# A change to a kernel

A Trainium2 kernel in Tile for eight cores. Each change is traced through the code before it is run; then its result is given, and at the end why.

## The inputs

From the reference program:

~~~python
kernel_name = 'mk_early_fusion_d1_tok_img768_r4_a2e494'
~~~

The reference program's inputs, by name, type and shape, before any split over the cores:

~~~text
x: bfloat16 [64, 1, 96, 96]
txt: bfloat16 [64, 128, 192]
L0_tok_W: bfloat16 [192, 256]
L0_attn_ln_g: bfloat16 [192]
L0_attn_ln_b: bfloat16 [192]
L0_attn_W_qkv: bfloat16 [192, 576]
L0_attn_b_qkv: bfloat16 [576]
L0_attn_qn_g: bfloat16 [16]
L0_attn_qn_b: bfloat16 [16]
L0_attn_kn_g: bfloat16 [16]
L0_attn_kn_b: bfloat16 [16]
L0_attn_W_proj: bfloat16 [192, 192]
L0_attn_b_proj: bfloat16 [192]
L0_ffn_gumbel_weights: bfloat16 [3]
L0_ffn_n1l_g: bfloat16 [192]
L0_ffn_n1l_b: bfloat16 [192]
L0_ffn_n1s_g: bfloat16 [192]
L0_ffn_n1s_b: bfloat16 [192]
L0_ffn_w_qkv: bfloat16 [192, 576]
L0_ffn_w_proj: bfloat16 [192, 192]
L0_ffn_b_proj: bfloat16 [192]
L0_ffn_n2l_g: bfloat16 [192]
L0_ffn_n2l_b: bfloat16 [192]
L0_ffn_n2s_g: bfloat16 [192]
L0_ffn_n2s_b: bfloat16 [192]
L0_ffn_w_fc1: bfloat16 [192, 768]
L0_ffn_b_fc1: bfloat16 [768]
L0_ffn_w_fc2: bfloat16 [768, 192]
L0_ffn_b_fc2: bfloat16 [192]
~~~

## The kernel

This version passes the check below.

~~~python
from concourse import act_sets, bass, mybir
from concourse.kernels.custom_comms.operand import DstId, remote_transfer
from concourse.libnrt import PhysicalAddress, get_dma_mask_from_physical, logical_to_physical_core_id
from concourse.masks import make_identity
F32 = mybir.dt.float32
BF = mybir.dt.bfloat16
ACTF = mybir.ActivationFunctionType
ALU = mybir.AluOpType
AX = mybir.AxisListType
EPS = 1e-5
DEN_LIMIT = 2.0 ** 62
LN_LIMIT = 42.9
LAG_LN = 2
LAG_DEN = 4
LAG_QH = 0
N_ARMS = 256
SEND_ENGINES = 8
TPARTS = (((0, 128, 0),), ((0, 128, 164),), ((0, 64, 128), (64, 100, 292)))
STAGGER = 7
PREP_AT = 8
MLP_LAG = 0
LN_EXP_SET = [a.name for a in act_sets.SETS].index("natural_log_exp_and_others")
VEC = ["attn_ln_g", "attn_ln_b", "ffn_n1s_g", "ffn_n1s_b", "ffn_n1l_g", "ffn_n1l_b",
       "ffn_n2s_g", "ffn_n2s_b", "ffn_n2l_g", "ffn_n2l_b"]
VI = {n: i for i, n in enumerate(VEC)}
def input_shard_spec():
    return {}
def kernel(tc, ins, outs):
    nc = tc.nc
    W = lambda n: ins["L0_" + n]
    out_d = outs[0]
    pid = nc.sync.partition_id()
    pid_act = nc.scalar.partition_id()
    import contextlib
    from itertools import chain
    def every_other(g):
        for r in g:
            yield r
            yield r
    es = contextlib.ExitStack()
    with es:
        cp = es.enter_context(tc.sbuf_pool(name="const", bufs=1))
        wp = es.enter_context(tc.sbuf_pool(name="work", bufs=2))
        pS = es.enter_context(tc.psum_pool(name="ps", bufs=2))
        pQ = es.enter_context(tc.psum_pool(name="pq", bufs=2))
        pM = es.enter_context(tc.psum_pool(name="pm", bufs=2))
        dp = es.enter_context(tc.tile_pool(name="dram", bufs=2, space=bass.MemoryType.DRAM))
        def c(shape, dt, name):
            return cp.tile(shape, dt, name=name)
        def ps_s(dt=F32):
            return pS.tile([128, 2, 512], dt, name="s", tag="s")
        def ps_o():
            return pM.tile([128, 512], F32, name="o", tag="m")
        def ps_q(shape, dt=F32):
            return pQ.tile(shape, dt, name="q", tag="q")
        def ps_m(shape, dt=F32):
            return pM.tile(shape, dt, name="m", tag="m")
        nc.scalar.add_instruction(mybir.InstLoadActFuncSet(
            name=nc.get_next_instruction_name(), engine=mybir.EngineType.Activation, act_func_set_id=LN_EXP_SET))
        ident = c([128, 128], BF, "ident")
        make_identity(nc, ident[:])
        ximt = [wp.tile([128, 4352], BF, name="xe", tag="xe", bufs=4) for _ in range(2)]
        xim = [z[:, 0:2304].rearrange("p (n w) -> p n w", n=24) for z in ximt]
        txt = [c([128, 2, 192], BF, f"txt{p}") for p in range(4)]
        h0s = [c([128, 192], F32, f"h0_{p}") for p in range(4)]
        for t in h0s:
            nc.vector.memset(t[:], 0.0)
        def load_img(i, n_act=0):
            for jj in range(8):
                eng, r = (nc.sync, pid) if jj < 8 - n_act else (nc.scalar, pid_act)
                src = ins["x"][bass.ds(r * 4 + (32 if i == 0 else 0), 4)].rearrange("b c (nh i) w -> i (b c nh) w", i=16)
                eng.dma_start(out=xim[i][16 * jj:16 * jj + 16, :, 0:89], in_=src[:, :, jj:jj + 89])
        def load_txt(p):
            off = 32 + 2 * p if p < 2 else 2 * (p - 2)
            src = ins["txt"][bass.ds(pid * 4 + off, 2)].rearrange("b (i t) c -> (b i) (t c)", t=2)
            nc.sync.dma_start(out=txt[p].rearrange("p t c -> p (t c)"), in_=src)
        raws = wp.tile([128, 4352], BF, name="xe", tag="xe", bufs=4)
        wt_raw = raws[:, 0:512].rearrange("p (k n) -> p k n", k=2)
        wq1_raw = raws[:, 512:1664].rearrange("p (k n) -> p k n", k=2)
        wq2_raw = raws[:, 1664:2816].rearrange("p (k n) -> p k n", k=2)
        w1_raw = raws[:, 2816:4352].rearrange("p (k n) -> p k n", k=2)
        vrow = c([16, 192], BF, "vrow")
        brow = ximt[0][:, 2304:2880]
        load_txt(0)
        nc.scalar.dma_start(out=wt_raw[:, 0], in_=W("tok_W")[0:128, :])
        nc.scalar.dma_start(out=wt_raw[0:64, 1], in_=W("tok_W")[128:192, :])
        for n in VEC[:2]:
            nc.scalar.dma_start(out=vrow[VI[n]:VI[n] + 1, :], in_=W(n)[:].unsqueeze(0))
        nc.scalar.dma_start(out=wq1_raw[:, 0], in_=W("attn_W_qkv")[0:128, :])
        nc.scalar.dma_start(out=wq1_raw[0:64, 1], in_=W("attn_W_qkv")[128:192, :])
        nc.scalar.dma_start(out=brow[64:65, :], in_=W("attn_b_qkv")[:].unsqueeze(0))
        load_img(0, 2)
        qkg = c([16, 3], BF, "qkg")
        for i, n in enumerate(["attn_qn_g", "attn_qn_b", "attn_kn_g"]):
            nc.sync.dma_start(out=qkg[:, i:i + 1], in_=W(n)[:].unsqueeze(1))
        for n in VEC[2:]:
            nc.sync.dma_start(out=vrow[VI[n]:VI[n] + 1, :], in_=W(n)[:].unsqueeze(0))
        load_txt(1)
        wp1_raw = c([65, 3, 192], BF, "wp1_raw")
        nc.vector.memset(wp1_raw[64:65, 1:3, :], 0.0)
        nc.gpsimd.dma_start(out=wp1_raw[64:65, 0, :], in_=W("attn_b_proj")[:].unsqueeze(0))
        nc.gpsimd.dma_start(out=wp1_raw[0:64], in_=W("attn_W_proj")[:, :].rearrange("(j p) c -> p j c", p=64))
        nc.gpsimd.dma_start(out=wq2_raw[:, 0], in_=W("ffn_w_qkv")[0:128, :])
        nc.gpsimd.dma_start(out=wq2_raw[0:64, 1], in_=W("ffn_w_qkv")[128:192, :])
        gum = c([128, 3], BF, "gum")
        nc.gpsimd.dma_start(out=gum[:], in_=W("ffn_gumbel_weights")[:].partition_broadcast(128))
        biasr = c([1, 192], BF, "biasr")
        nc.sync.dma_start(out=biasr[:], in_=W("ffn_b_fc2")[:].unsqueeze(0))
        load_img(1)
        load_txt(2)
        load_txt(3)
        wp2_raw = c([65, 3, 192], BF, "wp2_raw")
        nc.vector.memset(wp2_raw[64:65, 1:3, :], 0.0)
        nc.sync.dma_start(out=wp2_raw[64:65, 0, :], in_=W("ffn_b_proj")[:].unsqueeze(0))
        nc.sync.dma_start(out=wp2_raw[0:64], in_=W("ffn_w_proj")[:, :].rearrange("(j p) c -> p j c", p=64))
        nc.sync.dma_start(out=w1_raw[:, 0], in_=W("ffn_w_fc1")[0:128, :])
        nc.sync.dma_start(out=w1_raw[0:64, 1], in_=W("ffn_w_fc1")[128:192, :])
        w2_raw = c([128, 6, 192], BF, "w2_raw")
        nc.sync.dma_start(out=w2_raw[:], in_=W("ffn_w_fc2")[:, :].rearrange("(k p) c -> p k c", p=128))
        b1row = c([6, 128], BF, "b1row")
        nc.sync.dma_start(out=b1row[:], in_=W("ffn_b_fc1")[:].rearrange("(k p) -> k p", p=128))
        epsb = c([128, 1], F32, "epsb")
        nc.vector.memset(epsb[:], EPS)
        ones = c([128, 128], BF, "ones")
        nc.vector.memset(ones[:], 1.0)
        qh = [c([128, 24, 32], BF, f"qh{i}") for i in range(4)]
        for t in qh:
            nc.vector.memset(t[:], 0.0)
        Vt = [c([128, 4, 12, 32], BF, f"V{p}") for p in range(4)]
        for t in Vt:
            nc.vector.memset(t[:, 0:2, :, 16:32], 0.0)
            nc.vector.memset(t[:, 2:4], 0.0)
            nc.vector.memset(t[:, 0:2, 0, 16:17], 1.0)
            nc.vector.memset(t[0:36, 2, 0, 16:17], 1.0)
            nc.vector.memset(t[64:100, 3, 0, 16:17], 1.0)
        OH = c([128, 6, 32], BF, "OH")
        nc.gpsimd.memset(OH[:], 0.0)
        nc.gpsimd.memset(OH[:, 0, 6:32], 1.0)
        for r in range(6):
            nc.gpsimd.memset(OH[:, r, r:r + 1], 1.0)
        OHT = c([128, 3, 32], BF, "OHT")
        nc.gpsimd.memset(OHT[:], 0.0)
        for j in range(3):
            nc.gpsimd.memset(OHT[0:36, j, j:j + 1], 1.0)
            nc.gpsimd.memset(OHT[64:100, j, j + 3:j + 4], 1.0)
        perm = c([65, 128], BF, "perm")
        nc.vector.memset(perm[:], 0.0)
        nc.vector.tensor_copy(perm[0:64].rearrange("p (g d) -> p g d", g=4)[:, :, 0:16],
                              ident[0:64, 0:64].rearrange("p (g d) -> p g d", g=4))
        nc.vector.memset(perm[64:65, 16:17], 1.0)
        rep = c([16, 128], BF, "rep")
        nc.vector.memset(rep[:], 0.0)
        for g in range(4):
            nc.vector.tensor_copy(rep[:, 32 * g:32 * g + 16], ident[0:16, 0:16])
        osb = [c([128, 3, 192], BF, f"osb{p}") for p in range(4)]
        for t in osb:
            nc.gpsimd.memset(t[:, 2, :], 0.0)
        wT = c([128, 2, 192], BF, "wT")
        wt_p = c([128, 2, 256], BF, "wt_p")
        for z, n in ((0, 128), (1, 64)):
            for k in range(2):
                nc.vector.tensor_copy(wt_p[0:n, z, 128 * k:128 * k + 128].rearrange("o (j i) -> o j i", j=8),
                                      wt_raw[0:n, z, :].rearrange("o (i k j) -> o k j i", k=2, j=8)[:, k])
        for k in range(2):
            t = ps_m([128, 192], BF)
            nc.tensor.transpose(t[:, 0:128], wt_p[:, 0, 128 * k:128 * k + 128], ident[:])
            nc.tensor.transpose(t[:, 128:192], wt_p[0:64, 1, 128 * k:128 * k + 128], ident[0:64, 0:64])
            nc.vector.tensor_copy(wT[:, k, :], t[:])
        vcol = c([128, 2, 10], BF, "vcol")
        vcf = c([128, 2, 10], F32, "vcf")
        def vec_cols(n0, n1):
            t = ps_m([128, 2, 16], BF)
            n = n1
            nc.tensor.transpose(t[:, 0, 0:n], vrow[0:n, 0:128], ident[0:n, 0:n])
            nc.tensor.transpose(t[0:64, 1, 0:n], vrow[0:n, 128:192], ident[0:n, 0:n])
            for d in (vcol, vcf):
                nc.vector.tensor_copy(d[:, 0, n0:n1], t[:, 0, n0:n1])
                nc.vector.tensor_copy(d[0:64, 1, n0:n1], t[0:64, 1, n0:n1])
        vec_cols(0, 2)
        WA = c([128, 2, 576], BF, "WA")
        wg = [wp.tile([128, 3, 192], F32, name="x2", tag="x2", bufs=3).rearrange("p a b -> p (a b)") for _ in range(2)]
        nc.vector.memset(wg[1][64:128, :], 0.0)
        nc.scalar.activation(wg[0], wq1_raw[:, 0, :], ACTF.Identity, scale=vcf[:, 0, 0:1])
        nc.scalar.activation(wg[1][0:64, :], wq1_raw[0:64, 1, :], ACTF.Identity, scale=vcf[0:64, 1, 0:1])
        bps = ps_s()
        for n0, n1, b in ((0, 512, 0), (512, 576, 1)):
            nc.tensor.matmul(bps[64:65, b, 0:n1 - n0], lhsT=vcol[:, 0, 1:2], rhs=wq1_raw[:, 0, n0:n1], start=True, stop=False)
            nc.tensor.matmul(bps[64:65, b, 0:n1 - n0], lhsT=vcol[0:64, 1, 1:2], rhs=wq1_raw[0:64, 1, n0:n1], start=False, stop=True)
        nc.vector.tensor_tensor(wg[1][64:65, 0:512], bps[64:65, 0, :], brow[64:65, 0:512], ALU.add)
        nc.vector.tensor_tensor(wg[1][64:65, 512:576], bps[64:65, 1, 0:64], brow[64:65, 512:576], ALU.add)
        cmean = c([128, 2, 24], F32, "cmean")
        for k in range(2):
            wgv = wg[k][:, 0:384].rearrange("p (h d) -> p h d", d=16)
            nc.vector.tensor_reduce(cmean[:, k], wgv, axis=AX.X, op=ALU.add)
            nc.vector.tensor_scalar(cmean[:, k], cmean[:, k], 1.0 / 16, None, op0=ALU.mult)
            nc.vector.tensor_tensor(WA[:, k, 0:384].rearrange("p (h d) -> p h d", d=16), wgv,
                                    cmean[:, k, :].unsqueeze(2).to_broadcast([128, 24, 16]), ALU.subtract)
            nc.scalar.copy(WA[:, k, 384:576], wg[k][:, 384:576])
        qk_ps = ps_m([128, 4])
        nc.tensor.matmul(qk_ps[:, 0:3], lhsT=rep[:], rhs=qkg[:], start=True, stop=True)
        qaff = c([128, 5], F32, "qaff")
        nc.vector.tensor_copy(qaff[:, 0:3], qk_ps[:, 0:3])
        nc.vector.tensor_scalar(qaff[:, 3:5], qaff[:, 0:2], qaff[:, 2:3], 0.25, op0=ALU.mult, op1=ALU.mult)
        def proj_w(raw, dst):
            t = ps_s()
            nc.tensor.matmul(t[:, 0, 0:384], lhsT=perm[:], rhs=raw[:, 0:2, :].rearrange("p j c -> p (j c)"), start=True, stop=True)
            nc.tensor.matmul(t[:, 1, 0:192], lhsT=perm[:], rhs=raw[:, 2, :], start=True, stop=True)
            nc.scalar.copy(dst[:, 0:2, :].rearrange("p j c -> p (j c)"), t[:, 0, 0:384])
            nc.scalar.copy(dst[:, 2, :], t[:, 1, 0:192])
        Wp1 = c([128, 3, 192], BF, "Wp1")
        xh_i = [0]
        lnb = c([128, 2], F32, "lnb")
        nc.vector.memset(lnb[:, 0:1], EPS * EPS)
        nc.vector.memset(lnb[:, 1:2], EPS)
        def rstd_of(mv, double, nm):
            l = wp.tile([128, 3], F32, name="l" + nm, tag="l" + nm)
            r = wp.tile([128, 3], F32, name="r" + nm, tag="r" + nm, bufs=4)
            i = 0 if double else 1
            nc.scalar.activation(l[:], mv[:, :, 1], ACTF.Ln, bias=lnb[:, i:i + 1], scale=(1.0 + EPS) if double else 1.0)
            nc.scalar.activation(r[:], l[:], ACTF.Exp, scale=-0.5)
            return r
        def rstd_newton(mv):
            i32 = mybir.dt.int32
            v = wp.tile([128, 3], F32, name="nv", tag="ls", bufs=2)
            y = wp.tile([128, 3], F32, name="ny", tag="rs", bufs=4)
            t = wp.tile([128, 3], F32, name="nt", tag="ls1", bufs=2)
            nc.vector.tensor_scalar(v[:], mv[:, :, 1], EPS, None, op0=ALU.add)
            nc.vector.tensor_scalar(t[:].bitcast(i32), v[:].bitcast(i32), 1, None, op0=ALU.logical_shift_right)
            nc.vector.tensor_scalar(y[:].bitcast(i32), t[:].bitcast(i32), -1.0, float(0x5F3759DF), op0=ALU.mult, op1=ALU.add)
            nc.vector.tensor_scalar(v[:], v[:], -0.5, None, op0=ALU.mult)
            for _ in range(3):
                nc.vector.tensor_tensor(t[:], y[:], y[:], ALU.mult)
                nc.vector.tensor_tensor(t[:], t[:], v[:], ALU.mult)
                nc.vector.scalar_tensor_tensor(y[:], t[:], 1.5, y[:], op0=ALU.add, op1=ALU.mult)
            return y
        def layernorm(srcs, xT, x2, double, by_image=True, late=0):
            mv = wp.tile([128, 3, 2], F32, name="mv", tag="mv", bufs=4)
            st = wp.tile([128, 3, 6], F32, name="st", tag="st", bufs=4)
            for t in range(3):
                nc.vector.bn_stats(st[:, t, :], srcs[t])
            for t in range(3):
                nc.vector.bn_aggr(mv[:, t, :], st[:, t, :])
            nm = wp.tile([128, 3], F32, name="nm", tag="nm", bufs=4)
            nc.vector.tensor_scalar(nm[:], mv[:, :, 0], -1.0, None, op0=ALU.mult)
            rs = rstd_newton(mv) if late == 3 else rstd_of(mv, double, "s")
            if x2 is not None:
                rs1 = rstd_of(mv, False, "s1")
            yield
            x = wp.tile([128, 3, 256], BF, name="xh", tag="xh", bufs=3)
            nc.gpsimd.memset(x[:, :, 193:256], 0.0)
            nc.gpsimd.memset(x[:, :, 192:193], 1.0)
            for t in range(3):
                eng = nc.vector if late == 3 else nc.gpsimd
                eng.tensor_scalar(x[:, t, 0:192], srcs[t], nm[:, t:t + 1], rs[:, t:t + 1], op0=ALU.add, op1=ALU.mult)
            for _ in range(LAG_LN):
                yield "lag"
            if x2 is not None:
                for t in range(3):
                    nc.gpsimd.tensor_scalar(x2[:, t, :], srcs[t], nm[:, t:t + 1], rs1[:, t:t + 1], op0=ALU.add, op1=ALU.mult)
            for t in range(3):
                tp = ps_m([128, 2, 128], BF)
                for k in range(2):
                    nc.tensor.transpose(tp[:, k, :], x[:, t, k * 128:(k + 1) * 128], ident[:])
                if not by_image:
                    n = 128 if t < 2 else 100
                    nc.vector.tensor_copy(xT[:, :, t * 128:t * 128 + n], tp[:, :, 0:n])
                else:
                    c0, n = (64 * t, 64) if t < 2 else (128, 36)
                    nc.vector.tensor_copy(xT.rearrange("p k (a n) -> p k a n", a=2)[:, :, :, c0:c0 + n],
                                          tp.rearrange("p k (a n) -> p k a n", a=2)[:, :, :, 0:n])
            yield
        qh_i = [0]
        def new_xT():
            return wp.tile([128, 2, 328], BF, name="xT", tag="xT", bufs=4)
        def embed(p):
            hp = ps_m([128, 192])
            h0 = h0s[p]
            for a in range(2):
                b0 = (2 * (p % 2) + a) * 6
                for k in range(2):
                    c0 = b0 * 96 + 8 * k
                    lw = xim[p // 2].rearrange("p n w -> p (n w)")[:, c0:c0 + 561:16]
                    nc.tensor.matmul(hp[64 * a:64 * a + 36, :], lhsT=lw, rhs=wT[:, k, :], start=(k == 0), stop=(k == 1))
            for a in range(2):
                nc.vector.tensor_copy(h0[64 * a:64 * a + 36, :], hp[64 * a:64 * a + 36, :])
            yield
        def stage_A(p, st):
            h0 = h0s[p]
            srcs = [txt[p][:, 0, :], txt[p][:, 1, :], h0[:, :]]
            xT = new_xT()
            yield from layernorm(srcs, xT, None, True)
            ssq = wp.tile([128, 3, 24], F32, name="ssq", tag="ssq", bufs=4)
            lnv = wp.tile([128, 3, 24], F32, name="lnv", tag="lnv", bufs=2)
            rst = wp.tile([128, 3, 24], F32, name="rst", tag="rst", bufs=4)
            qT = wp.tile([128, 3, 328], BF, name="qT", tag="qT", bufs=3)
            kT = wp.tile([128, 3, 328], BF, name="kT", tag="kT", bufs=3)
            for t in range(3):
                yield "acq"
                qk = ps_q([128, 384])
                n = 128 if t < 2 else 100
                for r0, r1, c0 in TPARTS[t]:
                    for k, kk in ((0, 128), (1, 128)):
                        nc.tensor.matmul(qk[r0:r1, :], lhsT=xT[0:kk, k, c0:c0 + r1 - r0], rhs=WA[0:kk, k, 0:384], start=(k == 0), stop=(k == 1))
                qkv = qk[0:n].rearrange("p (h d) -> p h d", d=16)
                sq = wp.tile([128, 24, 16], BF, name="sq", tag="sq")
                nc.scalar.activation(sq[0:n], qkv, ACTF.Square)
                nc.vector.tensor_reduce(ssq[0:n, t, :], sq[0:n], axis=AX.X, op=ALU.add)
                value(p, xT, WA[:, :, 384:576], t)
                yield
                nc.scalar.activation(lnv[0:n, t, :], ssq[0:n, t, :], ACTF.Ln, bias=epsb[0:n], scale=1.0 / 16)
                nc.scalar.activation(rst[0:n, t, :], lnv[0:n, t, :], ACTF.Exp, scale=-0.5)
                yield
                q_ = qh[qh_i[0] % 4]
                qh_i[0] += 1
                nc.vector.tensor_tensor(q_[0:n, :, 0:16], qkv, rst[0:n, t, :].unsqueeze(2).to_broadcast([n, 24, 16]), ALU.mult)
                yield "rel"
                for _ in range(LAG_QH):
                    yield "lag"
                tp = ps_m([128, 6, 128], BF)
                for i in range(6):
                    nc.tensor.transpose(tp[:, i, 0:n], q_[0:n, 4 * i:4 * i + 4, :].rearrange("p h d -> p (h d)"), ident[0:n, 0:n])
                if t < 2:
                    qd, kd = qT[:, :, 164 * t:164 * t + 128], kT[:, :, 164 * t:164 * t + 128]
                    qs, ks = tp[:, 0:3, :], tp[:, 3:6, :]
                else:
                    qd, kd = [z.rearrange("p j (a n) -> p j a n", a=2)[:, :, :, 128:164] for z in (qT, kT)]
                    qs, ks = [tp[:, 3 * z:3 * z + 3, :].rearrange("p j (a n) -> p j a n", a=2)[:, :, :, 0:36] for z in range(2)]
                nc.vector.tensor_scalar(qd, qs, qaff[:, 3:4], qaff[:, 4:5], op0=ALU.mult, op1=ALU.add)
                nc.scalar.copy(kd, ks)
                yield
            st.update(srcs=srcs, qT=qT, kT=kT)
        def value(p, xT, w, t):
            vp = ps_m([128, 192])
            n = 128 if t < 2 else 100
            for r0, r1, c0 in TPARTS[t]:
                for k, kk in ((0, 128), (1, 128)):
                    nc.tensor.matmul(vp[r0:r1, :], lhsT=xT[0:kk, k, c0:c0 + r1 - r0], rhs=w[0:kk, k, :], start=(k == 0), stop=(k == 1))
            vv = vp.rearrange("p (h d) -> p h d", d=16)
            if t < 2:
                nc.vector.tensor_copy(Vt[p][:, t, :, 0:16], vv)
            else:
                nc.vector.tensor_copy(Vt[p][0:36, 2, :, 0:16], vv[0:36])
                nc.scalar.copy(Vt[p][64:100, 3, :, 0:16], vv[64:100])
        lrange = c([128, 2, 164], F32, "lrange")
        nc.vector.memset(lrange[:], 0.0)
        flag_i = c([1, 1], mybir.dt.int32, "flag_i")
        def range_flag():
            hi, f = c([128, 1], F32, "hi"), c([128, 1], BF, "flag")
            nc.vector.tensor_scalar(lrange[:, 1], lrange[:, 1], -1.0, None, op0=ALU.mult)
            nc.vector.tensor_reduce(hi[:], lrange.rearrange("p a n -> p (a n)"), axis=AX.X, op=ALU.max)
            nc.vector.tensor_scalar(f[:], hi[:], LN_LIMIT, None, op0=ALU.is_ge)
            n = ps_m([128, 2])
            nc.tensor.matmul(n[0:1, 0:1], lhsT=f[:], rhs=ones[:, 0:1], start=True, stop=True)
            nc.vector.tensor_copy(flag_i[:], n[0:1, 0:1])
        def attention_max(p, st):
            qT, kT = st["qT"], st["kT"]
            Pm = evs[0][:, 0:3936].rearrange("p (a g n) -> p a g n", a=2, g=4)
            Pt = wp.tile([128, 4, 492], BF, name="Pt", tag="Pt", bufs=2)
            nc.vector.memset(Pt[:], 0.0)
            for a in range(2):
                for q0, nq in ((0, 128), (128, 36)):
                    for u in range(2):
                        s = ps_s()
                        for j in range(3):
                            for gg in range(2):
                                g = 2 * u + gg
                                nc.tensor.matmul(s[0:nq, gg, j * 164:(j + 1) * 164],
                                                 lhsT=qT[32 * g:32 * g + 32, j, 164 * a + q0:164 * a + q0 + nq],
                                                 rhs=kT[32 * g:32 * g + 32, j, 164 * a:164 * a + 164],
                                                 start=(j == 0), stop=(j == 2), skip_group_check=True)
                        mx = wp.tile([128, 6], F32, name="mx", tag="mx")
                        sm = wp.tile([128, 6], F32, name="sm", tag="sm")
                        e = evs[1 + u][:, 0:1968].bitcast(F32).rearrange("p (g n) -> p g n", g=2)
                        pn = wp.tile([128, 2, 492], BF, name="RD", tag="RD", bufs=2)
                        for gg in range(2):
                            sv = s[0:nq, gg, 0:492].rearrange("p (j m) -> p j m", j=3)
                            ev_ = e[0:nq, gg].rearrange("p (j m) -> p j m", j=3)
                            m3, s3 = mx[0:nq, 3 * gg:3 * gg + 3], sm[0:nq, 3 * gg:3 * gg + 3]
                            nc.vector.tensor_reduce(m3, sv, axis=AX.X, op=ALU.max)
                            nc.vector.tensor_tensor(ev_, sv, m3.unsqueeze(2).to_broadcast([nq, 3, 164]), ALU.subtract)
                            nc.scalar.activation(ev_, ev_, ACTF.Exp)
                            nc.vector.tensor_reduce(s3, ev_, axis=AX.X, op=ALU.add)
                            nc.vector.reciprocal(s3, s3)
                            nc.vector.tensor_tensor(pn[0:nq, gg].rearrange("p (j m) -> p j m", j=3), ev_,
                                                    s3.unsqueeze(2).to_broadcast([nq, 3, 164]), ALU.mult)
                            for j in range(3):
                                g = 2 * u + gg
                                tp = ps_m([128, 2, 128], BF)
                                nc.tensor.transpose(tp[:, 0, 0:nq], pn[0:nq, gg, j * 164:j * 164 + 128], ident[0:nq, 0:nq])
                                nc.tensor.transpose(tp[64 * a:64 * a + 36, 1, 0:nq], pn[0:nq, gg, j * 164 + 128:j * 164 + 164], ident[0:nq, 0:nq])
                                c0 = j * 164 + q0
                                nc.vector.tensor_copy(Pm[:, a, g, c0:c0 + nq], tp[:, 0, 0:nq])
                                nc.vector.tensor_copy(Pt[64 * a:64 * a + 36, g, c0:c0 + nq], tp[64 * a:64 * a + 36, 1, 0:nq])
            yield
            yield from weighted_values(p, st, Pm, Pt, None)
        def attention(p, st):
            qT, kT = st["qT"], st["kT"]
            big = wp.tile([128, 6, 2, 356], BF, name="big", tag="big", bufs=4)
            bigf = big.rearrange("p k i n -> p (k i n)")[:, 0:3936].rearrange("p (a g n) -> p a g n", a=2, g=4)
            Pm = [bigf[:, 0], bigf[:, 1]]
            for a in range(2):
                P = Pm[a]
                for u in range(2):
                    s = ps_s()
                    for j in range(3):
                        for gg in range(2):
                            g = 2 * u + gg
                            nc.tensor.matmul(s[:, gg, j * 164:(j + 1) * 164],
                                             lhsT=kT[32 * g:32 * g + 32, j, 164 * a:164 * a + 128],
                                             rhs=qT[32 * g:32 * g + 32, j, 164 * a:164 * a + 164],
                                             start=(j == 0), stop=(j == 2), skip_group_check=True)
                    nc.scalar.activation(P[:, 2 * u:2 * u + 2, :], s[:, :, 0:492], ACTF.Exp)
                    yield
            Pt = wp.tile([128, 4, 492], BF, name="Pt", tag="Pt", bufs=2)
            for u in range(2):
                s = ps_s()
                for j in range(3):
                    for a in range(2):
                        m = 64 if a == 0 else 36
                        for gg in range(2):
                            g = 2 * u + gg
                            nc.tensor.matmul(s[64 * a:64 * a + m, gg, j * 164:(j + 1) * 164],
                                             lhsT=kT[32 * g:32 * g + 32, j, 164 * a + 128:164 * a + 128 + m],
                                             rhs=qT[32 * g:32 * g + 32, j, 164 * a:164 * a + 164],
                                             start=(j == 0), stop=(j == 2), skip_group_check=True)
                nc.scalar.activation(Pt[0:100, 2 * u:2 * u + 2, :], s[0:100, :, 0:492], ACTF.Exp)
                yield
            D = ps_o()
            for r in range(6):
                a, j = divmod(r, 3)
                for g in range(4):
                    nc.tensor.matmul(D[32 * g:32 * g + 32, 0:164], lhsT=OH[:, r, :], rhs=Pm[a][:, g, j * 164:(j + 1) * 164],
                                     start=(r == 0), stop=False, skip_group_check=True, tile_position=(0, 32 * g))
            for j in range(3):
                for g in range(4):
                    nc.tensor.matmul(D[32 * g:32 * g + 32, 0:164], lhsT=OHT[0:100, j, :], rhs=Pt[0:100, g, j * 164:(j + 1) * 164],
                                     start=False, stop=(j == 2), skip_group_check=True, tile_position=(0, 32 * g))
            ld = wp.tile([128, 164], F32, name="ld", tag="ld", bufs=2)
            rd = wp.tile([128, 164], BF, name="rd", tag="rd", bufs=3)
            dcl = wp.tile([128, 164], F32, name="dcl", tag="dcl", bufs=2)
            nc.vector.tensor_scalar(dcl[:], D[:, 0:164], 1.0 / DEN_LIMIT, DEN_LIMIT, op0=ALU.max, op1=ALU.min)
            nc.scalar.activation(ld[:], dcl[:], ACTF.Ln)
            nc.vector.tensor_tensor(lrange[:, 0], lrange[:, 0], ld[:], ALU.max)
            nc.vector.tensor_tensor(lrange[:, 1], lrange[:, 1], ld[:], ALU.min)
            nc.scalar.activation(rd[:], ld[:], ACTF.Exp, scale=-1.0)
            direct = p == 3 and "x2" in st
            if not direct:
                R = wp.tile([128, 6, 164], BF, name="RD", tag="RD", bufs=2)
                rdd = dp.tile([4, 32, 164], BF, name="rdd", tag="rdd")
                nc.sync.dma_start(out=rdd.rearrange("g r n -> (g r) n"), in_=rd[:])
                nc.sync.dma_start(out=R[:], in_=rdd[:, 0:6, :].rearrange("g r n -> g (r n)").unsqueeze(1).to_broadcast([4, 32, 984]))
            for _ in range(0 if direct else LAG_DEN):
                yield "lag"
            if direct:
                rp = ps_s()
                for r in range(6):
                    nc.tensor.matmul(rp[:, r // 3, 164 * (r % 3):164 * (r % 3) + 164], lhsT=sel[:, r], rhs=rd[:],
                                     start=(r % 3 == 0), stop=(r % 3 == 2), skip_group_check=True)
                R = wp.tile([128, 6, 164], BF, name="RD", tag="RD", bufs=2)
                nc.scalar.copy(R.rearrange("p (a j) n -> p a (j n)", a=2), rp[:, :, 0:492])
                for _ in weighted_values(p, st, Pm, Pt, R):
                    pass
                nc.scalar.activation(junk[:], R[:, 0, 0:1], ACTF.Gelu)
                range_flag()
                return
            yield from weighted_values(p, st, Pm, Pt, R)
        junk = c([128, 1], BF, "junk")
        sel = c([128, 6, 128], BF, "sel")
        for r in range(6):
            nc.gpsimd.tensor_copy(sel[:, r].rearrange("p (g d) -> p g d", g=4),
                                  ident.rearrange("p (g d) -> p g d", g=4)[:, :, r:r + 1].to_broadcast([128, 4, 32]))
        OT3 = c([128, 3, 356], BF, "OT3")
        x23 = c([128, 3, 192], F32, "x23")
        def weighted_values(p, st, Pm, Pt, R):
            OT = OT3 if p == 3 and "x2" in st else wp.tile([128, 3, 356], BF, name="OT", tag="OT", bufs=2)
            nc.gpsimd.memset(OT[:, :, 292:320], 0.0)
            for a in range(2):
                O = ps_o()
                for j in range(3):
                    for g in range(4):
                        h = 4 * j + g
                        nc.tensor.matmul(O[32 * g:32 * g + 32, j * 164:(j + 1) * 164], lhsT=Vt[p][:, a, h, :], rhs=(Pm[a] if R is not None else Pm[:, a])[:, g, j * 164:(j + 1) * 164],
                                         start=(j == 0), stop=False, skip_group_check=True, tile_position=(0, 32 * g))
                for j in range(3):
                    for g in range(4):
                        h = 4 * j + g
                        nc.tensor.matmul(O[32 * g:32 * g + 32, j * 164:(j + 1) * 164], lhsT=Vt[p][0:100, 2 + a, h, :], rhs=Pt[0:100, g, j * 164:(j + 1) * 164],
                                         start=False, stop=(j == 2), skip_group_check=True, tile_position=(0, 32 * g))
                Ov = O[:, 0:492].rearrange("p (j n) -> p j n", j=3)
                o_txt = OT[:, :, 0:256].rearrange("p j (t m) -> p j t m", t=2)[:, :, :, 64 * a:64 * a + 64]
                o_img = OT[:, :, 256 + 64 * a:292 + 64 * a]
                v_txt, v_img = Ov[:, :, 0:128].rearrange("p j (t m) -> p j t m", t=2), Ov[:, :, 128:164]
                if R is None:
                    nc.vector.tensor_copy(o_txt, v_txt)
                    nc.vector.tensor_copy(o_img, v_img)
                else:
                    Ra = R[:, 3 * a:3 * a + 3, :]
                    nc.vector.tensor_tensor(o_txt, v_txt, Ra[:, :, 0:128].rearrange("p j (t m) -> p j t m", t=2), ALU.mult)
                    nc.vector.tensor_tensor(o_img, v_img, Ra[:, :, 128:164], ALU.mult)
                yield
            st["OT"] = OT
        def proj(st, w, resid, dst):
            OT = st["OT"]
            for t in range(3):
                y = ps_m([128, 192])
                n = 128 if t < 2 else 100
                for j in range(3):
                    nc.tensor.matmul(y[0:n, :], lhsT=OT[:, j, 128 * t:128 * t + n], rhs=w[:, j, :], start=(j == 0), stop=(j == 2))
                nc.vector.tensor_tensor(dst[0:n, t, :], y[0:n, :], resid[t][0:n], ALU.add)
            yield
        h1s = [c([128, 3, 192], F32, f"h1_{p}") for p in range(4)]
        for t in h1s:
            nc.gpsimd.memset(t[96:128, 2, :], 0.0)
        def stage_C(p, st):
            h1 = h1s[p]
            grp = 0 if p < 2 else 1
            xT = new_xT()
            x2 = x23 if p == 3 else wp.tile([128, 3, 192], F32, name="x2", tag="x2", bufs=3)
            yield from layernorm([h1[:, t, :] for t in range(3)], xT, x2, True)
            qT = wp.tile([128, 3, 328], BF, name="qT", tag="qT", bufs=3)
            kT = wp.tile([128, 3, 328], BF, name="kT", tag="kT", bufs=3)
            for j in range(3):
                for dst, w in ((qT, Wq2[grp]), (kT, Wk2[grp])):
                    s = ps_m([128, 2, 164])
                    for k, kk in ((0, 128), (1, 128)):
                        lw = w[0:kk, k, j * 128:(j + 1) * 128]
                        nc.tensor.matmul(s.rearrange("p a n -> p (a n)"), lhsT=lw, rhs=xT[0:kk, k, :], start=(k == 0), stop=(k == 1))
                    if dst is qT:
                        nc.vector.tensor_copy(dst[:, j, :], s.rearrange("p a n -> p (a n)"))
                    else:
                        nc.scalar.copy(dst[:, j, :], s.rearrange("p a n -> p (a n)"))
                value(p, xT, Wv2[grp], j)
                yield
            st.update(x2=x2, qT=qT, kT=kT)
        xTE = [c([128, 2, 356], BF, f"xTE{p}") for p in range(4)]
        def stage_E1(p, y2):
            nc.gpsimd.tensor_tensor(h1s[p][:], h1s[p][:], y2[:], ALU.add)
            yield from layernorm([y2[:, t, :] for t in range(3)], xTE[p], None, False, by_image=False, late=p)
        VARIANTS = [(0, (0, 1), 192), (1, (0,), 96), (2, (0,), 64)]
        hTs = {}
        def fc1(grp, v):
            xTs = [xTE[p] for p in ((0, 1) if grp == 0 else (2, 3))]
            ks = VARIANTS[v][1]
            if (grp, v) not in hTs:
                hTs[grp, v] = wp.tile([128, 6, 2, 356], BF, name="big", tag="big", bufs=4)
            h = hTs[grp, v]
            col = v if grp == 0 else 3
            for kh in range(6):
                s = ps_s()
                for i in range(2):
                    for k in ks:
                        lw = W1[grp][:, k, :] if v == 0 else W1m[v]
                        nc.tensor.matmul(s[:, i, 0:356], lhsT=lw[:, kh * 128:(kh + 1) * 128], rhs=xTs[i][:, k, :],
                                         start=(k == 0), stop=(k == ks[-1]))
                nc.scalar.activation(h[:, kh, :, :], s[:, :, 0:356], ACTF.Gelu, bias=b1c[:, kh, col:col + 1])
                yield
        tails = {}
        def fc2(p):
            grp, i = p // 2, p % 2
            variants = VARIANTS if grp == 0 else VARIANTS[:1]
            ya = ps_q([128, 2, 256])
            if grp not in tails:
                tails[grp] = ps_m([128, 2, 256])
            spots = [(0, ya[:, 0]), (1, ya[:, 1]), (2, tails[grp][:, i])]
            for t, y in spots:
                n = 128 if t < 2 else 100
                nc.tensor.matmul(y[0:n, 0:192], lhsT=ones[:, 0:n], rhs=b2r[:, grp, :], start=(t == 0 or t == 2 and i == 0),
                                 stop=False, skip_group_check=True)
            for v, ks, wd in variants:
                w = W2s[v] if grp == 0 else w2_raw
                last = v == variants[-1][0]
                for kh in range(6):
                    for t, y in spots:
                        n = 128 if t < 2 else 100
                        nc.tensor.matmul(y[0:n, 0:wd], lhsT=hTs[grp, v][:, kh, i, 128 * t:128 * t + n], rhs=w[:, kh, 0:wd],
                                         start=False, stop=last and kh == 5, skip_group_check=True)
                    if last and kh == 5:
                        break
                    yield
            for t, y in spots:
                n = 128 if t < 2 else 100
                nc.vector.tensor_tensor(osb[p][0:n, t, :], y[0:n, 0:192], h1s[p][0:n, t, :], ALU.add)
            sends.append(p)
            yield
        sends = []
        def send(cc, p):
            ev = evs[p]
            for arm in tc.SwitchCoreId([mybir.EngineType.Pool], n=N_ARMS):
                to = arm.logical - arm.logical % 8
                rank = arm.logical % 8
                if rank == 0:
                    cc.wait_entry_barrier(synchronizes=[ev[:]])
                    cc.wait_inc(cc.sems[p], 7 * SEND_ENGINES, acquire=[ev[:]])
                else:
                    pd = logical_to_physical_core_id(to, arm.node_id_4, trn_type="TRN2")
                    free = get_dma_mask_from_physical(arm.pa.phys, pd)
                    mine = [e for e in range(16) if free >> e & 1][:SEND_ENGINES]
                    assert len(mine) == SEND_ENGINES
                    pa = PhysicalAddress.from_phys(pd)
                    cc.remote_dma_fused([remote_transfer(
                        dst_ids=[DstId(rid=pa.rid, pnc=pa.pnc)], dma_engine_mask=sum(1 << e for e in mine),
                        remote_sem=cc.sems[p].sem, src=osb[p].rearrange("p t c -> p (t c)"),
                        dst=ev[:, (rank - 1) * 576:rank * 576])])
        def write_out(p):
            lo = 32 if p < 2 else 0
            view = out_d[lo:lo + 32].rearrange("(r f) t c -> f t r c", f=4)
            evv = evs[p][:, 0:4032].rearrange("p (r n) -> p r n", r=7)
            for a in range(2):
                f = 2 * (p % 2) + a
                dst = view[f, 36:164].rearrange("(i t) r c -> i r t c", t=2).rearrange("i r t c -> i r (t c)")
                eng = nc.sync
                eng.dma_start(out=dst[:, 1:8], in_=evv[64 * a:64 * a + 64, :, 0:384])
                eng.dma_start(out=view[f, 0:36, 1:8], in_=evv[64 * a:64 * a + 36, :, 384:576])
                eng.dma_start(out=dst[:, 0], in_=osb[p][64 * a:64 * a + 64, 0:2, :].rearrange("p t c -> p (t c)"))
                eng.dma_start(out=view[f, 0:36, 0], in_=osb[p][64 * a:64 * a + 36, 2, :])
        Wq2, Wk2, Wv2, W1, W1m = [], [], [], [], {}
        def prep2():
            vec_cols(2, 10)
            for grp, nm in ((0, "n1s"), (1, "n1l")):
                ig, ib = VI[f"ffn_{nm}_g"], VI[f"ffn_{nm}_b"]
                wq, wk, wv = c([128, 2, 384], BF, f"wq2_{grp}"), c([128, 2, 384], BF, f"wk2_{grp}"), c([128, 2, 192], BF, f"wv2_{grp}")
                nc.gpsimd.memset(wq[:], 0.0)
                nc.gpsimd.memset(wk[:], 0.0)
                nc.gpsimd.memset(wv[64:128, 1, :], 0.0)
                for k, kk in ((0, 128), (1, 64)):
                    for dst, o, sc in ((wq, 0, 0.25), (wk, 192, 1.0)):
                        nc.gpsimd.tensor_scalar(dst[0:kk, k, :].rearrange("p (h d) -> p h d", d=32)[:, :, 0:16],
                                                wq2_raw[0:kk, k, o:o + 192].rearrange("p (h d) -> p h d", d=16),
                                                vcol[0:kk, k, ig:ig + 1], sc, op0=ALU.mult, op1=ALU.mult)
                        yield
                    nc.gpsimd.tensor_scalar(wv[0:kk, k, :], wq2_raw[0:kk, k, 384:576], vcol[0:kk, k, ig:ig + 1], 1.0, op0=ALU.mult, op1=ALU.mult)
                bps = ps_s()
                for o, b in ((0, 0), (384, 1)):
                    nc.tensor.matmul(bps[64:65, b, 0:192], lhsT=vcol[:, 0, ib:ib + 1], rhs=wq2_raw[:, 0, o:o + 192], start=True, stop=False)
                    nc.tensor.matmul(bps[64:65, b, 0:192], lhsT=vcol[0:64, 1, ib:ib + 1], rhs=wq2_raw[0:64, 1, o:o + 192], start=False, stop=True)
                nc.vector.tensor_scalar(wq[64:65, 1, :].rearrange("p (h d) -> p h d", d=32)[:, :, 0:16],
                                        bps[64:65, 0, 0:192].rearrange("p (h d) -> p h d", d=16), 0.25, None, op0=ALU.mult)
                nc.vector.tensor_copy(wv[64:65, 1, :], bps[64:65, 1, 0:192])
                Wq2.append(wq); Wk2.append(wk); Wv2.append(wv)
                yield
        gf = c([128, 3], F32, "gf")
        WpL, WpS = c([128, 3, 192], BF, "WpL"), c([128, 3, 192], BF, "WpS")
        b2r = c([128, 2, 192], BF, "b2r")
        nc.gpsimd.memset(b2r[:], 0.0)
        b1c = c([128, 6, 4], F32, "b1c")
        W2s = []
        def mask_row(dst, src, n):
            nc.gpsimd.tensor_scalar(dst[:, 0:64], src[:, 0:64], gf[0:n, 2:3], 1.0, op0=ALU.mult, op1=ALU.mult)
            nc.gpsimd.tensor_scalar(dst[:, 64:96], src[:, 64:96], gf[0:n, 1:2], 1.0, op0=ALU.mult, op1=ALU.mult)
            nc.gpsimd.tensor_scalar(dst[:, 96:192], src[:, 96:192], gf[0:n, 0:1], 1.0, op0=ALU.mult, op1=ALU.mult)
        def prep3():
            nc.gpsimd.tensor_copy(gf[:, 0:1], gum[:, 0:1])
            nc.gpsimd.tensor_tensor(gf[:, 1:2], gf[:, 0:1], gum[:, 1:2], ALU.add)
            nc.gpsimd.tensor_tensor(gf[:, 2:3], gf[:, 1:2], gum[:, 2:3], ALU.add)
            proj_w(wp2_raw, WpL)
            yield
            mask_row(WpS[:, 0, :], WpL[:, 0, :], 128)
            yield
            nc.gpsimd.tensor_scalar(WpS[:, 1, :], WpL[:, 1, :], gf[:, 0:1], 1.0, op0=ALU.mult, op1=ALU.mult)
            nc.gpsimd.tensor_scalar(WpS[0:64, 1, 0:96], WpL[0:64, 1, 0:96], gf[0:64, 1:2], 1.0, op0=ALU.mult, op1=ALU.mult)
            nc.gpsimd.tensor_scalar(WpS[:, 2, :], WpL[:, 2, :], gf[:, 0:1], 1.0, op0=ALU.mult, op1=ALU.mult)
            mask_row(b2r[0:1, 0, :], biasr[:], 1)
            nc.gpsimd.tensor_copy(b2r[0:1, 1, :], biasr[:])
            yield
        def prep4():
            for grp, nm in ((0, "n2s"), (1, "n2l")):
                ig = VI[f"ffn_{nm}_g"]
                w = c([128, 2, 768], BF, f"w1_{grp}")
                nc.gpsimd.memset(w[64:128, 1, :], 0.0)
                for k, kk in ((0, 128), (1, 64)):
                    nc.gpsimd.tensor_scalar(w[0:kk, k, :], w1_raw[0:kk, k, :], vcol[0:kk, k, ig:ig + 1], 1.0, op0=ALU.mult, op1=ALU.mult)
                    yield
                W1.append(w)
                yield
            for v, rows in ((1, 96), (2, 64)):
                w = c([128, 768], BF, f"w1m_{v}")
                nc.gpsimd.memset(w[64:128, :], 0.0)
                nc.vector.tensor_copy(w[0:rows, :], W1[0][0:rows, 0, :])
                W1m[v] = w
                yield
            B4 = c([128, 2, 4], BF, "B4")
            isb, ilb = VI["ffn_n2s_b"], VI["ffn_n2l_b"]
            nc.vector.memset(B4[:], 0.0)
            nc.vector.tensor_copy(B4[:, 0, 0:1], vcol[:, 0, isb:isb + 1])
            nc.vector.tensor_copy(B4[0:64, 1, 0:1], vcol[0:64, 1, isb:isb + 1])
            nc.vector.tensor_copy(B4[0:96, 0, 1:2], vcol[0:96, 0, isb:isb + 1])
            nc.vector.tensor_copy(B4[0:64, 0, 2:3], vcol[0:64, 0, isb:isb + 1])
            nc.vector.tensor_copy(B4[:, 0, 3:4], vcol[:, 0, ilb:ilb + 1])
            nc.vector.tensor_copy(B4[0:64, 1, 3:4], vcol[0:64, 1, ilb:ilb + 1])
            t = ps_m([128, 16], BF)
            nc.tensor.transpose(t[:, 0:6], b1row[:], ident[0:6, 0:6])
            b1t = c([128, 6], F32, "b1t")
            nc.vector.tensor_copy(b1t[:], t[:, 0:6])
            bp = ps_m([128, 6, 4])
            for kh in range(6):
                nc.tensor.matmul(bp[:, kh, :], lhsT=w1_raw[:, 0, kh * 128:(kh + 1) * 128], rhs=B4[:, 0, :], start=True, stop=False)
                nc.tensor.matmul(bp[:, kh, :], lhsT=w1_raw[0:64, 1, kh * 128:(kh + 1) * 128], rhs=B4[0:64, 1, :], start=False, stop=True)
            nc.vector.tensor_tensor(b1c[:], bp[:], b1t[:].unsqueeze(2).to_broadcast([128, 6, 4]), ALU.add)
            for v, wd in ((0, 192), (1, 96), (2, 64)):
                w = c([128, 6, wd], BF, f"w2s_{v}")
                nc.gpsimd.tensor_scalar(w[:], w2_raw[:, :, 0:wd], gum[:, v:v + 1], 1.0, op0=ALU.mult, op1=ALU.mult)
                W2s.append(w)
                yield
        def pair(p, attend=None):
            st = {}
            grp = 0 if p < 2 else 1
            if attend is None:
                yield from embed(p)
            att = attend or attention
            yield from stage_A(p, st)
            yield from att(p, st)
            yield from proj(st, Wp1, st["srcs"], h1s[p])
            yield from stage_C(p, st)
            yield from att(p, st)
            if p < 3:
                yield from finish(p, st["OT"], st["x2"])
        def finish(p, OT, x2):
            yield from proj({"OT": OT}, WpS if p < 2 else WpL, [x2[:, t, :] for t in range(3)], x2)
            yield from stage_E1(p, x2)
        def preps():
            proj_w(wp1_raw, Wp1)
            yield
            yield from prep2()
            yield from prep3()
            yield from prep4()
            for _ in range(4):
                ev = wp.tile([128, 4352], BF, name="xe", tag="xe", bufs=4)
                for q in range(4):
                    nc.gpsimd.memset(ev[:, 1008 * q:1008 * q + 1008], 0.0)
                    yield
                evs.append(ev)
        evs = []
        ET = mybir.EngineType
        with tc.manual_schedule(engines={ET.PE, ET.Pool}):
            streams = [[pair(p), 0, STAGGER * p] for p in range(4)]
            streams.insert(1, [preps(), 0, PREP_AT])
            tokens = 2
            waiting = set()
            tick = 0
            live = list(streams)
            while live:
                for sm in list(live):
                    if tick < sm[2]:
                        continue
                    if id(sm) in waiting:
                        if tokens == 0:
                            continue
                        waiting.discard(id(sm))
                        tokens -= 1
                    try:
                        r = next(sm[0])
                    except StopIteration:
                        live.remove(sm)
                        continue
                    if r == "acq":
                        waiting.add(id(sm))
                    elif r == "rel":
                        tokens += 1
                tick += 1
        flagged = nc.values_load(flag_i[:], min_val=0, max_val=256)
        with tc.If(flagged > 0, preferred_fallthrough_block=False):
            for p in range(4):
                for _ in pair(p, attention_max):
                    pass
        with tc.manual_schedule(engines={ET.PE, ET.Pool}):
            with tc.collective(replica_groups=[list(range(8))], shared_outs=[e[:] for e in evs], sems=4) as cc:
                def flush():
                    while sends:
                        p = sends.pop(0)
                        send(cc, p)
                        write_out(p)
                hidden = chain(fc1(0, 0), fc1(0, 1), fc1(0, 2), fc1(1, 0))
                rest = finish(3, OT3, x23)
                first, second, third = fc2(0), fc2(1), fc2(2)
                def step(g, n=1):
                    for _ in range(n):
                        next(g, None)
                        flush()
                for n in range(24):
                    step(hidden)
                    if n >= 1:
                        step(rest)
                    if 7 <= n < 13:
                        step(first)
                    elif 13 <= n < 18:
                        step(first, 2)
                    elif n >= 18:
                        step(first)
                    if 13 <= n < 18:
                        step(second)
                    elif n >= 18:
                        step(second, 5)
                    if n >= 22:
                        step(third, 2)
                step(third, 6)
                step(fc2(3), 6)
~~~

## The check

Each version is built for the chip and then run in the instruction-level simulator with its race detector on. The run must end, and the outputs must be finite and agree with the reference within bounds. A version can fail by a data race, a semaphore race, a deadlock, NaN or inf, wrong values, a read of memory that it has not written, or a refusal by the build. The simulator fills memory that was never written with NaN and refuses most reads of bytes that still belong to an earlier tile. Tile gives a tile its slot at its first write; tiles of one tag take their slots in the order in which the code first writes them, while other ready work may be reordered; a deadlock over slots is found when the kernel is built.

## Change 1, to the kernel above

~~~diff
--- before.py
+++ after.py
@@ -538,7 +538,7 @@
             yield from layernorm([y2[:, t, :] for t in range(3)], xTE[p], None, False, by_image=False, late=p)
         VARIANTS = [(0, (0, 1), 192), (1, (0,), 96), (2, (0,), 64)]
         hTs = {}
-        def fc1(grp, v):
+        def fc1(grp, v, only=(0, 1)):
             xTs = [xTE[p] for p in ((0, 1) if grp == 0 else (2, 3))]
             ks = VARIANTS[v][1]
             if (grp, v) not in hTs:
@@ -547,12 +547,13 @@
             col = v if grp == 0 else 3
             for kh in range(6):
                 s = ps_s()
-                for i in range(2):
+                for i in only:
                     for k in ks:
                         lw = W1[grp][:, k, :] if v == 0 else W1m[v]
                         nc.tensor.matmul(s[:, i, 0:356], lhsT=lw[:, kh * 128:(kh + 1) * 128], rhs=xTs[i][:, k, :],
                                          start=(k == 0), stop=(k == ks[-1]))
-                nc.scalar.activation(h[:, kh, :, :], s[:, :, 0:356], ACTF.Gelu, bias=b1c[:, kh, col:col + 1])
+                i0, i1 = only[0], only[-1] + 1
+                nc.scalar.activation(h[:, kh, i0:i1, :], s[:, i0:i1, 0:356], ACTF.Gelu, bias=b1c[:, kh, col:col + 1])
                 yield
         tails = {}
         def fc2(p):
@@ -769,28 +770,23 @@
                         p = sends.pop(0)
                         send(cc, p)
                         write_out(p)
-                hidden = chain(fc1(0, 0), fc1(0, 1), fc1(0, 2), fc1(1, 0))
+                hidden = chain(*[fc1(0, v, (i,)) for i in range(2) for v in range(3)], fc1(1, 0))
                 rest = finish(3, OT3, x23)
                 first, second, third = fc2(0), fc2(1), fc2(2)
                 def step(g, n=1):
                     for _ in range(n):
                         next(g, None)
                         flush()
-                for n in range(24):
+                for n in range(42):
                     step(hidden)
                     if n >= 1:
                         step(rest)
-                    if 7 <= n < 13:
-                        step(first)
-                    elif 13 <= n < 18:
-                        step(first, 2)
-                    elif n >= 18:
-                        step(first)
-                    if 13 <= n < 18:
+                    if n >= 7:
+                        step(first, 2 if n < 11 else 1)
+                    if n >= 21:
                         step(second)
-                    elif n >= 18:
-                        step(second, 5)
-                    if n >= 22:
+                    if n >= 38:
+                        step(second)
                         step(third, 2)
                 step(third, 6)
                 step(fc2(3), 6)
~~~

### Trace

1. Hunks, in order.
 - `fc1(grp, v, only=(0, 1))`: new argument, no buffer.
 - `for i in only:` and `s[:, i0:i1, 0:356]` into `h[:, kh, i0:i1, :]`: PSUM tag "s" (two tiles of two banks each), tag "big" (four slots), `xTE`.
 - `hidden`: six half passes for group 0, then `fc1(1, 0)`.
 - Loop: 42 trips, with new step counts for `first`, `second` and `third`. It touches the order of reads of `hTs`, the tags "q" and "m", and the order in which `send` is issued.

2. Operands of the half pass. With `only=(0,)`, `i0, i1 = 0, 1`. The activation reads `s[:, 0:1, 0:356]`, which is bank 0 of the tile, and writes `h[:, kh, 0:1, :]`. With `(1,)` it is `s[:, 1:2, 0:356]`, bank 1. Is the unused bank read? No: the slice covers exactly the `i` that the matmuls wrote. Each matmul output is 356 fp32, within one 2 KiB bank, and `start=(k == 0)` clears only its own bank. For v = 1 and 2, `ks` is `(0,)`, so start and stop fall on one matmul. This closes.

3. Tag "big". Are the four slots enough? `if (grp, v) not in hTs` makes one tile per pair (grp, v). First writes come in the order (0,0) at n=0, (0,1) at n=6, (0,2) at n=12, and (1,0) at n=36. The second passes at n=18..35 find the tile in `hTs`. Four tiles use four slots, and the attention tiles that held them have had their last accesses in the earlier block. No cycle.

4. The counts of `hidden`. Each `fc1` yields six times, once per kh. When one generator ends, `chain` enters the next within the same `next`, so no step is wasted. Thus n=0..5 is (0,0) i=0; 6..11 (0,1) i=0; 12..17 (0,2) i=0; 18..35 the same three for i=1; n=36+kh is `fc1(1, 0)` at kh. The last, n=41, writes kh=5. That gives 36 + 6 = 42 steps, equal to `range(42)`.

5. `rest`. `proj` yields once, and `layernorm` four times (after the statistics, two lags, one at the end). So n=1..5 does the work and n=6 ends it. `xTE[3]` is written by the transposes and copies at n=5, long before `fc1(1, 0)` at n=36. Its "m" tiles are finished before n=7, when `fc2(0)` takes `tails[0]`. This closes.

6. `first` = `fc2(0)`. Its m-th `next` runs the bias matmuls (m=1) and then kh index m-1 over v-major order; for 18 indices the 18th also evacuates, because `if last and kh == 5: break` precedes the yield. At n=7..10 two steps each: indices 0..7. At n=10 indices 6 and 7 are (0,1) kh 0 and 1, written at n=6 and 7. From n=11 the index is n-3, written at hidden step n-3. The last is n=20, index 17, written at n=17. Every read follows its write.

7. `second` = `fc2(1)` reads i=1. At n=21 index 0, written at n=18; at a middle trip, n=30, index 9, written at n=27; at n=38 index 17, written at n=35. The extra `step(second)` at n=38 finds the generator exhausted and `next(g, None)` returns. This closes.

8. PSUM slots of `fc2`. "q" has two slots: `ya` of `first` is done at n=20, `ya` of `second` at n=38, `third` starts after that. "m" holds `tails[0]` from n=7 to n=38 and `tails[1]` from n=38: two at most. Does `tails[0][:, 1]` still accumulate correctly when it opens 14 trips later with `start` False? The Trainium skill says `first_mm` clears the whole bank on the written quadrants; `fc2(0)` covers 100 partitions, thus all four quadrants, and its later matmuls set bits only in columns 0..191. Columns 256..447 still have clear bits, so the first bias matmul of `fc2(1)` overwrites. This closes.

9. `third` = `fc2(2)`, group 1: `VARIANTS[:1]`, six steps, index = kh, the sixth also evacuating. The gate is `if n >= 38:` with `step(third, 2)`. At n=38: kh 0 and 1, written at n=36 and 37. At n=39: kh 2 and 3, written at n=38 and at n=39 (`step(hidden)` comes first in the trip). At n=40: kh 4 and kh 5. Hidden step n=40 writes kh 4. Is kh 5 written by then? Step 4 puts kh 5 of `fc1(1, 0)` at n=41.

10. Follow that read. At n=40 the sixth `next` of `third` issues, for each of the three spots, `lhsT=hTs[grp, v][:, kh, i, 128 * t:128 * t + n]` with grp=1, v=0, kh=5, i=0. The only writer of those columns under that tile is `nc.scalar.activation(h[:, kh, i0:i1, :], ...)` at n=41, later in the code. Could reordering help? The tracked dependence goes from an earlier access to a later one, so the write becomes a write after a read and is held behind the matmul; moreover PE keeps code order under `manual_schedule`. The read therefore precedes the write on every schedule.

11. What lies in those bytes? kh=5, i=0 is columns 3560..3915 of a 4272-column "big" tile. The slot was last used by an `attention` tile, whose probabilities fill columns 0:3936, so the bytes were written by that earlier tile and not by `hTs[1, 0]`. The simulator refuses most reads of bytes that belong to an earlier tile. The original loop read only kh 0..3 by its last trip (n=22 and 23, two each), with `hidden` already at kh 5 before `step(third, 6)`, so the count was safe there.

12. Remaining places. `step(third, 6)` after the loop finds nothing left. `fc2(3)` runs after n=41 and reads all of `hTs[1, 0]` written. `send` order stays 0, 1, 2, 3, with `osb[p]` written before each. The `send` for p=2 at n=40 would come after the faulty evacuation.

13. Weighing. No deadlock, PSUM conflict or operand fault was found. The one fault is certain: the kh=5 matmuls of `fc2(2)` are issued one trip before `fc1(1, 0)` writes kh=5. It should be met as a read of another tile's bytes, before any wrong value reaches an output.

Verdict before the run: it reads memory that it has not written, or goes out of bounds (chance of passing: 3 in 100).

### Result

The version read memory that it had not written, or went out of bounds.

~~~text
concourse.bass_interp.WorkerFailure: Worker process crashed during simulation: 1 (exit code 1), 2 (exit code 1), 3 (exit code 1), 4 (exit code 1), 5 (exit code 1), 6 (exit code 1), 7 (exit code 1), 8 (exit code 1)
Worker 1 raised RuntimeError: Attempt to read data for sbuf tensor big_8202 (id: 617) accessed memory that's potentially conflicting with
- big_2536 (line 398, id: 260)
(The other workers' errors are in this exception's `raised`, and on stderr.)
~~~

## Trying a fix

Steps 9 to 11 found this fault. The refused tensor big_8202 is hTs[1, 0]; big_2536 is the earlier attention tile in its slot. At n=40 `third` reads kh=5, which `hidden` writes at n=41. A gate one trip later puts reads and write in order.

~~~diff
--- before.py
+++ after.py
@@ -786,5 +786,5 @@
                     if n >= 21:
                         step(second)
-                    if n >= 38:
+                    if n >= 39:
                         step(second)
                         step(third, 2)
~~~

`third` now reads kh 0 and 1 at n=39, 2 and 3 at n=40, 4 and 5 at n=41, where `hidden` writes kh 5 first. `second` still ends at n=38 after its 18 steps, so "q" and "m" hold no more tiles than before. All 6 steps of `third` fit in the loop. A second fault, hidden so far by the refusal, is the remaining risk: the half passes and the late opening of `tails[0][:, 1]` have not been checked to the end. Chance of passing: 92 in 100.

The patched version passed the check.

The pass confirms the gate `if n >= 39:`. The patch cures the fault: kh 4 and 5 are read at n=41, after `step(hidden)` writes kh 5, and all three double steps of `third` stay in the loop. Every line of the half passes is kept; only the start of `third` moves one trip later. The patched version was not run on a chip. The check found no other fault.

## Why change 1 failed

The deciding rule is stated by the check: most reads of bytes that still belong to an earlier tile are refused, and this matmul's `lhsT` read was one of them.

Before the change these lines were protected by the counts. The passing kernel took only kh 0 to 3 inside its loop, at n=22 and n=23, and kh 4 and 5 were written in those same two trips.

On a chip (not run) the matmuls would multiply stale probabilities and the kh=5 hidden values would come too late, so the p=2 output would be wrong.

The trace in hindsight. Steps 9 and 10 decided it, and step 11 gave the form in which the fault is met. The recounts agree: 36 + 6 = 42 trips, `first` ending at n=20, `second` at n=38, columns 3560 to 3915. Step 10 leaned on the behaviour of `manual_schedule`, which no printed line defines, though the tracked write after read suffices. The patched version's pass bears out steps 3 and 8: slots of "big", "q" and "m" at the build, and the late opening of `tails[0][:, 1]` in the simulator.

To carry over. When a hand-interleaved producer and consumer generator get new step counts, tabulate for every trip the last index written and the last index read, up to the final trips where the consumer's rate exceeds the producer's.
